# Rounding of the gained, turned tile in `turn_normalised` moved to the vector engine, and the first load of `x` moved to the GPSIMD queue

A Trainium2 kernel in raw Bass, reviewed for correctness before it was run.

## The reference

~~~python
import numpy as np
import jax
import jax.numpy as jnp
def _softmax(x, axis=-1):
    return jax.nn.softmax(x, axis=axis)
def _gelu(x):
    return jax.nn.gelu(x, approximate=True)
def _silu(x):
    return jax.nn.silu(x)
def _sigmoid(x):
    return jax.nn.sigmoid(x)
def _layernorm(x, axis=-1, eps=1e-05):
    m = jnp.mean(x, axis=axis, keepdims=True)
    v = jnp.var(x, axis=axis, keepdims=True)
    return (x - m) / jnp.sqrt(v + eps)
def _scatter_add(tgt, idx, src, axis=0):
    return tgt.at[idx].add(src)
def _segment_sum(src, seg, n):
    return jax.ops.segment_sum(src, seg, n)
kernel_name = 'mk_gps_d1_gnn_r8_ab5e6f'
def setup_inputs(seed: int=0):
    np.random.seed(seed)
    _w = jnp.asarray
    def _rec_inputs():
        import jax
        import jax.numpy as jnp
        _gk = jax.random.key(seed)
        x = -7.329e-05 + 0.9999 * jax.random.normal(jax.random.fold_in(_gk, 1), (1250, 512), jnp.float32)
        src = jax.random.randint(jax.random.fold_in(_gk, 2), (40000,), 0, 1250, jnp.int32)
        dst = jax.random.randint(jax.random.fold_in(_gk, 3), (40000,), 0, 1250, jnp.int32)
        _o = jnp.argsort(dst, stable=True)
        src = src[_o]
        dst = dst[_o]
        return (x, src, dst)
    x, src, dst = _rec_inputs()
    def _L0_gnn_setup():
        import jax, jax.numpy as jnp
        import numpy as np
        N_NODES = 12500
        N_EDGES = 37500
        def _gcn_conv(x, W, b, src, dst, n):
            h = x @ W
            loop = jnp.arange(n, dtype=src.dtype)
            s = jnp.concatenate([src, loop])
            d = jnp.concatenate([dst, loop])
            deg = jax.ops.segment_sum(jnp.ones(s.shape[0], dtype=x.dtype), d, num_segments=n)
            dinv = jnp.where(deg > 0, jax.lax.rsqrt(deg), jnp.zeros_like(deg))
            norm = dinv[s] * dinv[d]
            out = jax.ops.segment_sum(h[s] * norm[:, None], d, num_segments=n)
            return out + b
        key = jax.random.key(seed)
        ks = jax.random.split(key, 10)
        x = jax.random.normal(ks[0], (N_NODES, 512), dtype=jnp.float32)
        edge_index = jax.random.randint(ks[1], (2, N_EDGES), 0, N_NODES, dtype=jnp.int32)
        def lin(k, fan_in, fan_out):
            s = 1.0 / np.sqrt(fan_in)
            return jax.random.uniform(k, (fan_in, fan_out), jnp.float32, -s, s)
        W1 = lin(ks[2], 512, 256)
        b1 = jnp.zeros((256,), jnp.float32)
        W2 = lin(ks[3], 256, 128)
        b2 = jnp.zeros((128,), jnp.float32)
        W3 = lin(ks[4], 128, 128)
        b3 = jnp.zeros((128,), jnp.float32)
        s4 = 1.0 / np.sqrt(512)
        W4 = jax.random.uniform(ks[5], (512, 512), jnp.float32, -s4, s4)
        b4 = jax.random.uniform(ks[6], (512,), jnp.float32, -s4, s4)
        return {'x': x, 'W1': W1, 'b1': b1, 'W2': W2, 'b2': b2, 'W3': W3, 'b3': b3, 'W4': W4, 'b4': b4, 'edge_index': edge_index}
    _L0_gnn_all = _L0_gnn_setup()
    _L0_gnn_in = {k: v for k, v in _L0_gnn_all.items() if k in ('W1', 'b1', 'W2', 'b2', 'W3', 'b3', 'W4', 'b4')}
    del _L0_gnn_all
    def _L0_mix_setup():
        import jax, jax.numpy as jnp
        import numpy as np
        B, T, D = (4, 1024, 512)
        H, S = (8, 16)
        HD = D // H
        PRUNE_THRESH = 0.02
        key = jax.random.key(seed)
        ks = jax.random.split(key, 8)
        base_centers = jax.random.normal(ks[0], (H, S, HD), jnp.float32) * 0.3
        center_deltas = jax.random.normal(ks[1], (H, S, HD), jnp.float32) * 0.1
        log_scales = jnp.full((H, S), -0.5, jnp.float32) + 0.1 * jax.random.normal(ks[2], (H, S), jnp.float32)
        log_amps = jnp.full((H, S), -1.0, jnp.float32) + 0.1 * jax.random.normal(ks[3], (H, S), jnp.float32)
        movement_scale_param = jnp.array([0.05], jnp.float32)
        temperature = jnp.ones((1,), jnp.float32)
        qkv_w = jax.random.normal(ks[4], (3 * D, D), jnp.float32) * (1.0 / np.sqrt(D))
        out_w = jax.random.normal(ks[5], (D, D), jnp.float32) * (1.0 / np.sqrt(D))
        x = jax.random.normal(ks[6], (B, T, D), jnp.float32)
        return {'x': x, 'base_centers': base_centers, 'center_deltas': center_deltas, 'log_scales': log_scales, 'log_amps': log_amps, 'movement_scale_param': movement_scale_param, 'temperature': temperature, 'qkv_w': qkv_w, 'out_w': out_w}
    _L0_mix_all = _L0_mix_setup()
    _L0_mix_in = {k: v for k, v in _L0_mix_all.items() if k in ('base_centers', 'center_deltas', 'log_scales', 'log_amps', 'movement_scale_param', 'temperature', 'qkv_w', 'out_w')}
    del _L0_mix_all
    def _L0_ffn_setup():
        import jax, jax.numpy as jnp
        import numpy as np
        EPS = 1e-05
        TOP_K = 2
        def layer_norm(x, g, b):
            m = x.mean(-1, keepdims=True)
            v = ((x - m) ** 2).mean(-1, keepdims=True)
            return (x - m) / jnp.sqrt(v + EPS) * g + b
        key = jax.random.key(seed)
        ks = jax.random.split(key, 8)
        B, S, D, E, H = (8, 512, 512, 8, 256)
        x = jax.random.normal(ks[0], (B, S, D), dtype=jnp.float32)
        Wg = jax.random.normal(ks[1], (D, E), dtype=jnp.float32) * 0.02
        W1 = jax.random.normal(ks[2], (E, D, H), dtype=jnp.float32) * 0.02
        b1 = jnp.zeros((E, H), dtype=jnp.float32)
        W2 = jax.random.normal(ks[3], (E, H, D), dtype=jnp.float32) * 0.02
        b2 = jnp.zeros((E, D), dtype=jnp.float32)
        ln_g = jnp.ones((D,), dtype=jnp.float32)
        ln_b = jnp.zeros((D,), dtype=jnp.float32)
        out_g = jnp.ones((D,), dtype=jnp.float32)
        out_b = jnp.zeros((D,), dtype=jnp.float32)
        return {'x': x, 'Wg': Wg, 'W1': W1, 'b1': b1, 'W2': W2, 'b2': b2, 'ln_g': ln_g, 'ln_b': ln_b, 'out_g': out_g, 'out_b': out_b}
    _L0_ffn_all = _L0_ffn_setup()
    _L0_ffn_in = {k: v for k, v in _L0_ffn_all.items() if k in ('Wg', 'W1', 'b1', 'W2', 'b2', 'ln_g', 'ln_b', 'out_g', 'out_b')}
    del _L0_ffn_all
    return {'x': x, 'src': src, 'dst': dst, 'L0_gnn_W1': _L0_gnn_in['W1'], 'L0_gnn_b1': _L0_gnn_in['b1'], 'L0_gnn_W2': _L0_gnn_in['W2'], 'L0_gnn_b2': _L0_gnn_in['b2'], 'L0_gnn_W3': _L0_gnn_in['W3'], 'L0_gnn_b3': _L0_gnn_in['b3'], 'L0_gnn_W4': _L0_gnn_in['W4'], 'L0_gnn_b4': _L0_gnn_in['b4'], 'L0_mix_base_centers': _L0_mix_in['base_centers'], 'L0_mix_center_deltas': _L0_mix_in['center_deltas'], 'L0_mix_log_scales': _L0_mix_in['log_scales'], 'L0_mix_log_amps': _L0_mix_in['log_amps'], 'L0_mix_movement_scale_param': _L0_mix_in['movement_scale_param'], 'L0_mix_temperature': _L0_mix_in['temperature'], 'L0_mix_qkv_w': _L0_mix_in['qkv_w'], 'L0_mix_out_w': _L0_mix_in['out_w'], 'L0_ffn_Wg': _L0_ffn_in['Wg'], 'L0_ffn_W1': _L0_ffn_in['W1'], 'L0_ffn_b1': _L0_ffn_in['b1'], 'L0_ffn_W2': _L0_ffn_in['W2'], 'L0_ffn_b2': _L0_ffn_in['b2'], 'L0_ffn_ln_g': _L0_ffn_in['ln_g'], 'L0_ffn_ln_b': _L0_ffn_in['ln_b'], 'L0_ffn_out_g': _L0_ffn_in['out_g'], 'L0_ffn_out_b': _L0_ffn_in['out_b']}
def reference(x, src, dst, L0_gnn_W1, L0_gnn_b1, L0_gnn_W2, L0_gnn_b2, L0_gnn_W3, L0_gnn_b3, L0_gnn_W4, L0_gnn_b4, L0_mix_base_centers, L0_mix_center_deltas, L0_mix_log_scales, L0_mix_log_amps, L0_mix_movement_scale_param, L0_mix_temperature, L0_mix_qkv_w, L0_mix_out_w, L0_ffn_Wg, L0_ffn_W1, L0_ffn_b1, L0_ffn_W2, L0_ffn_b2, L0_ffn_ln_g, L0_ffn_ln_b, L0_ffn_out_g, L0_ffn_out_b):
    import jax
    import jax.numpy as jnp
    def _L0_gnn_ref(x, W1, b1, W2, b2, W3, b3, W4, b4, edge_index):
        import jax, jax.numpy as jnp
        import numpy as np
        N_NODES = 12500
        N_EDGES = 37500
        def _gcn_conv(x, W, b, src, dst, n):
            h = x @ W
            loop = jnp.arange(n, dtype=src.dtype)
            s = jnp.concatenate([src, loop])
            d = jnp.concatenate([dst, loop])
            deg = jax.ops.segment_sum(jnp.ones(s.shape[0], dtype=x.dtype), d, num_segments=n)
            dinv = jnp.where(deg > 0, jax.lax.rsqrt(deg), jnp.zeros_like(deg))
            norm = dinv[s] * dinv[d]
            out = jax.ops.segment_sum(h[s] * norm[:, None], d, num_segments=n)
            return out + b
        n = x.shape[0]
        src, dst = (edge_index[0], edge_index[1])
        x1 = jax.nn.relu(_gcn_conv(x, W1, b1, src, dst, n))
        x2 = jax.nn.relu(_gcn_conv(x1, W2, b2, src, dst, n))
        x3 = jax.nn.relu(_gcn_conv(x2, W3, b3, src, dst, n))
        xc = jnp.concatenate([x1, x2, x3], axis=1)
        return xc @ W4.T + b4
    def _L0_mix_ref(x, base_centers, center_deltas, log_scales, log_amps, movement_scale_param, temperature, qkv_w, out_w):
        import jax, jax.numpy as jnp
        import numpy as np
        B, T, D = (4, 1024, 512)
        H, S = (8, 16)
        HD = D // H
        PRUNE_THRESH = 0.02
        b, t, d = x.shape
        h, s, hd = base_centers.shape
        qkv = (x @ qkv_w.T).reshape(b, t, 3, h, hd)
        q, k, v = (qkv[:, :, 0], qkv[:, :, 1], qkv[:, :, 2])
        ms = jax.nn.sigmoid(movement_scale_param[0]) * 0.1
        centers = base_centers + center_deltas * ms
        scales = jnp.clip(jnp.exp(log_scales), 0.0001, 2.0)
        amps = jnp.exp(log_amps)
        eff_amps = amps * (amps > PRUNE_THRESH).astype(amps.dtype)
        inv_var = 0.5 / (scales ** 2 + 1e-08)
        c_sq = jnp.sum(centers ** 2, -1)
        def splat_weights(tok):
            d2 = jnp.sum(tok ** 2, -1)[..., None] + c_sq[None, None] - 2.0 * jnp.einsum('bthd,hsd->bths', tok, centers)
            return jnp.exp(-d2 * inv_var[None, None]) * eff_amps[None, None]
        qw = splat_weights(q)
        kw = splat_weights(k)
        temp = jnp.maximum(temperature[0], 0.1)
        logits = jnp.einsum('bihs,bjhs->bijh', qw, kw) / temp
        attn = jax.nn.softmax(logits, axis=2)
        out = jnp.einsum('bijh,bjhd->bihd', attn, v).reshape(b, t, d)
        return out @ out_w.T
    def _L0_ffn_ref(x, Wg, W1, b1, W2, b2, ln_g, ln_b, out_g, out_b):
        import jax, jax.numpy as jnp
        import numpy as np
        EPS = 1e-05
        TOP_K = 2
        def layer_norm(x, g, b):
            m = x.mean(-1, keepdims=True)
            v = ((x - m) ** 2).mean(-1, keepdims=True)
            return (x - m) / jnp.sqrt(v + EPS) * g + b
        xn = layer_norm(x, ln_g, ln_b)
        logits = jnp.einsum('bsd,de->bse', xn, Wg)
        probs = jax.nn.softmax(logits, axis=-1)
        top_p, top_i = jax.lax.top_k(probs, TOP_K)
        conf = top_p / top_p.sum(-1, keepdims=True)
        h = jax.nn.gelu(jnp.einsum('bsd,edh->bseh', xn, W1) + b1)
        o = jnp.einsum('bseh,ehd->bsed', h, W2) + b2
        sel = jnp.take_along_axis(o, top_i[..., None], axis=2)
        combined = jnp.einsum('bskd,bsk->bsd', sel, conf)
        return layer_norm(x + combined, out_g, out_b)
    edge_index = jnp.stack([src, dst])
    xn = _layernorm(x, axis=-1)
    x = x + _L0_gnn_ref(xn, L0_gnn_W1, L0_gnn_b1, L0_gnn_W2, L0_gnn_b2, L0_gnn_W3, L0_gnn_b3, L0_gnn_W4, L0_gnn_b4, edge_index) + _L0_mix_ref(xn[None], L0_mix_base_centers, L0_mix_center_deltas, L0_mix_log_scales, L0_mix_log_amps, L0_mix_movement_scale_param, L0_mix_temperature, L0_mix_qkv_w, L0_mix_out_w)[0]
    x = x + _L0_ffn_ref(_layernorm(x, axis=-1)[None], L0_ffn_Wg, L0_ffn_W1, L0_ffn_b1, L0_ffn_W2, L0_ffn_b2, L0_ffn_ln_g, L0_ffn_ln_b, L0_ffn_out_g, L0_ffn_out_b)[0]
    return x
_drawn_inputs = setup_inputs
def setup_inputs(seed=0):
    import zlib
    import numpy as np
    out = dict(_drawn_inputs(seed))
    spreads = {'L0_gnn_b1': (0.0, 0.297),
     'L0_gnn_b2': (0.0, 0.346),
     'L0_gnn_b3': (0.0, 0.368),
     'L0_ffn_b1': (0.0, 0.8),
     'L0_ffn_b2': (0.0, 0.1),
     'L0_ffn_ln_g': (1.0, 0.6),
     'L0_ffn_ln_b': (0.0, 0.501),
     'L0_ffn_out_g': (1.0, 0.2),
     'L0_ffn_out_b': (0.0, 0.1)}
    factors = {'L0_gnn_W2': 5.609, 'L0_gnn_W3': 5.787}
    for name, (base, spread) in spreads.items():
        noise = np.random.default_rng([zlib.crc32(name.encode()), seed]).standard_normal(out[name].shape)
        drawn = base * np.exp(spread * noise) if base else spread * noise
        out[name] = jnp.asarray(drawn.astype(out[name].dtype))
    for name, factor in factors.items():
        out[name] = (out[name] * factor).astype(out[name].dtype)
    return out
~~~

## The kernel before

This version passed the check below.

Parts that the change does not touch are left out, as marked.

~~~python
from contextlib import ExitStack
import concourse.bass as bass
from concourse import mybir
ALU = mybir.AluOpType
ACT = mybir.ActivationFunctionType
AX = mybir.AxisListType
F32 = mybir.dt.float32
F32R = mybir.dt.float32r
F16 = mybir.dt.float16
I32 = mybir.dt.int32
R = 125
DUO = 2
ROUND = 12582912.0
def tools(nc, ctx, phase):
    def sb(name, shape, dtype=F32):
        return ctx.enter_context(nc.sbuf_tensor(f"{phase}_{name}", shape, dtype))
    def banks(name, count):
        return ctx.enter_context(nc.psum_tensor(f"{phase}_{name}", [128, count, 512], F32))
    def sem(name):
        return ctx.enter_context(nc.semaphore(f"{phase}_{name}"))
    return sb, banks, sem
def cleared_semaphores(nc, ctx, phase):
# ... lines 23 to 26 left out
    def sem(name):
        taken.append(nc.alloc_semaphore(f"{phase}_{name}"))
# ... lines 29 to 31 left out
def adjacency(nc, src, dst, ident, zero_hot, adj, dinv):
# ... lines 33 to 38 left out
    with ExitStack() as ctx:
# ... lines 40 to 93 left out
        turn_groups = [(0, 4), (4, 8), (8, tiles)]
        @block.sync
        def _(sp):
            sp.dma_start(src_i[:, :], src.rearrange("(g e) -> g e", e=2 * DUO * R)).then_inc(edges_in, 16)
            sp.dma_start(dst_i[:, :], dst.rearrange("(g e) -> g e", e=2 * DUO * R)).then_inc(edges_in, 16)
        @block.gpsimd
        def _(pool):
            nc.gpsimd.iota(node_row[:, :], [[1, n_nodes]], base=0, channel_multiplier=0,
                           allow_small_or_imprecise_dtypes=True).then_inc(iotas, 1)
# ... lines 103 to 108 left out
            for b in range(tiles):
                own = rows[:, b % 3, b * R:(b + 1) * R]
                pool.wait_ge(counts_out, b + 1)
                nc.gpsimd.tensor_tensor(own, own, ident[0:R, 0:R], ALU.add).then_inc(loops_in, 1)
        @block.vector
# ... lines 114 to 177 left out
        def _(act):
# ... lines 179 to 182 left out
            def blocks_out(b):
                for n, (t0, t1) in enumerate(turn_groups):
                    act.wait_ge(block_turned, 3 * b + n + 1)
                    nc.scalar.copy(adj[:, t0:t1, b * R:(b + 1) * R],
                                   ps[0:R, 6 + (b + n) % 2, 0:(t1 - t0) * R].rearrange("p (t n) -> p t n", n=R)).then_inc(block_out, 1)
            for b in range(tiles):
# ... lines 189 to 255 left out
def turn_normalised(nc, name, x_tiles, ident, turned_hi, turned_lo, eps, gain=None, offset=None, known=None,
                    rows_in=None):
    tiles = x_tiles.shape[1]
    width = x_tiles.shape[2]
    blocks = width // 128
    with ExitStack() as ctx:
        sb, banks, sem = tools(nc, ctx, name)
        stats = sb("stats", [R, 2, 6])
        moments = sb("moments", [R, tiles, 2]) if known is None else known
        root = sb("root", [R, tiles])
        scale = sb("scale", [R, tiles])
        eps_col = sb("eps_col", [R, 1])
        unit = sb("unit", [R, 2, width])
        affine = sb("affine", [128, 2, blocks * R])
        gains = sb("gains", [128, 2, blocks])
        ps = banks("ps", 2)
        eps_in = sem("eps_in")
        stats_ready = sem("stats_ready")
        moments_ready = sem("moments_ready")
        root_ready = sem("root_ready")
        scale_ready = sem("scale_ready")
        unit_ready = sem("unit_ready")
        turned = sem("turned")
        hi_ready = sem("hi_ready")
        lo_ready = sem("lo_ready")
        gains_in = sem("gains_in")
        affine_ready = sem("affine_ready")
        block = ctx.enter_context(nc.Block())
        def turned_view(n):
            return ps[:, n % 2, 0:blocks * R].rearrange("p (k n) -> p k n", n=R)
        @block.sync
        def _(sp):
            for n, row in enumerate((gain, offset)):
                if row is not None:
                    sp.dma_start(gains[:, n, :], row.rearrange("(k p) -> p k", p=128),
                                 allow_slow_non_contiguous=True).then_inc(gains_in, 16)
        @block.gpsimd
        def _(pool):
            nc.gpsimd.memset(eps_col[:, :], eps).then_inc(eps_in, 1)
        @block.vector
        def _(dve):
            if rows_in is not None:
                dve.wait_ge(rows_in, 16)
            for t in range(tiles if known is None else 0):
                if t >= 2:
                    dve.wait_ge(moments_ready, t - 1)
                nc.vector.bn_stats(stats[:, t % 2, :], x_tiles[:, t, :]).then_inc(stats_ready, 1)
                dve.wait_ge(stats_ready, t + 1)
                nc.vector.bn_aggr(moments[:, t, :], stats[:, t % 2, :]).then_inc(moments_ready, 1)
            dve.wait_ge(root_ready, 1)
            nc.vector.reciprocal(scale[:, :], root[:, :]).then_inc(scale_ready, 1)
            dve.wait_ge(scale_ready, 1)
            for t in range(tiles + 1):
                if t < tiles:
                    if t >= 2:
                        dve.wait_ge(turned, t - 1)
                    nc.vector.tensor_scalar(unit[:, t % 2, :], x_tiles[:, t, :], moments[:, t, 0:1], scale[:, t:t + 1],
                                            ALU.subtract, ALU.mult).then_inc(unit_ready, 1)
                if t >= 1:
                    n = t - 1
                    at = slice(n * R, (n + 1) * R)
                    dve.wait_ge(hi_ready, n + 1)
                    whole = turned_view(n) if gain is None else affine[:, n % 2, :].rearrange("p (k n) -> p k n", n=R)
                    nc.vector.tensor_tensor(turned_lo[:, :, at], whole, turned_hi[:, :, at].bitcast(F32),
                                            ALU.subtract).then_inc(lo_ready, 1)
        @block.scalar
        def _(act):
            if known is None:
                act.wait_ge(moments_ready, tiles)
            act.wait_ge(eps_in, 1)
            nc.scalar.activation(root[:, :], moments[:, :, 1], ACT.Sqrt, bias=eps_col[:, 0:1]).then_inc(root_ready, 1)
            for t in range(tiles):
                act.wait_ge(turned, t + 1)
                whole = turned_view(t)
                if gain is not None:
                    act.wait_ge(gains_in, 32)
                    if t >= 2:
                        act.wait_ge(lo_ready, t - 1)
                    whole = affine[:, t % 2, :].rearrange("p (k n) -> p k n", n=R)
                    for k in range(blocks):
                        last = nc.scalar.activation(whole[:, k, :], turned_view(t)[:, k, :], ACT.Identity,
                                                    scale=gains[:, 0, k:k + 1], bias=gains[:, 1, k:k + 1])
                    last.then_inc(affine_ready, 1)
                    act.wait_ge(affine_ready, t + 1)
                nc.scalar.copy(turned_hi[:, :, t * R:(t + 1) * R], whole).then_inc(hi_ready, 1)
        @block.tensor
        def _(pe):
            for t in range(tiles):
                pe.wait_ge(unit_ready, t + 1)
                if t >= 2:
                    pe.wait_ge(lo_ready, t - 1)
                for k in range(blocks):
                    last = nc.tensor.transpose(turned_view(t)[:, k, :], unit[:, t % 2, k * 128:(k + 1) * 128],
                                               ident[0:R, 0:R])
                last.then_inc(turned, 1)
def spans(width, step):
    return [(a, min(a + step, width)) for a in range(0, width, step)]
def graph_layers(nc, turned_hi, turned_lo, adj, dinv, weights, biases, kept):
    n_nodes = adj.shape[2]
    tiles = n_nodes // R
    chunks = spans(n_nodes, 500)
    sizes = [tuple(w.shape) for w in weights]
    with ExitStack() as ctx:
        sb, banks, sem = tools(nc, ctx, "graph")
        w1 = sb("w1", [128, sizes[0][0] // 128, sizes[0][1]])
        w1_hi = sb("w1_hi", [128, sizes[0][0] // 128, sizes[0][1]], F32R)
        w1_lo = sb("w1_lo", [128, sizes[0][0] // 128, sizes[0][1]], F32R)
        w2 = sb("w2", [128, sizes[1][0] // 128, sizes[1][1]])
        w3 = sb("w3", [128, sizes[2][0] // 128, sizes[2][1]])
        bias = sb("bias", [128, 4])
        projected = sb("projected", [R, tiles, sizes[0][1]])
        ps = banks("ps", 8)
        w1_in = sem("w1_in")
        w_in = sem("w_in")
        w1_part = sem("w1_part")
        rows_done = sem("rows_done")
        rows_out = sem("rows_out")
        gathered = sem("gathered")
        kept_ready = sem("kept_ready")
        block = ctx.enter_context(nc.Block())
        layers = [(None, 4, None, 2, 0), (w2, 2, 0, 1, 2), (w3, 1, 2, 1, 3)]
        @block.sync
        def _(sp):
            sp.dma_start(w1[:, :, :], weights[0].rearrange("(k p) n -> p k n", p=128)).then_inc(w1_in, 16)
            sp.dma_start(w2[:, :, :], weights[1].rearrange("(k p) n -> p k n", p=128)).then_inc(w_in, 16)
            sp.dma_start(w3[:, :, :], weights[2].rearrange("(k p) n -> p k n", p=128)).then_inc(w_in, 16)
            at = 0
            for b in biases:
                m = b.shape[0] // 128
                sp.dma_start(bias[:, at:at + m], b.rearrange("(m p) -> p m", p=128),
# ... lines 386 to 416 left out
        def _(pe):
# ... lines 418 to 421 left out
            for n in range(3):
# ... lines 423 to 426 left out
                for t in range(tiles):
# ... lines 428 to 431 left out
                    for k in range(depth):
                        if n:
                            last = nc.tensor.matmul(to, kept[:, source + k, at], w[:, k, :],
                                                    start=(k == 0), stop=(k == depth - 1))
                        else:
                            nc.tensor.matmul(to, turned_hi[:, k, at], w1_hi[:, k, :], start=(k == 0), stop=False)
                            nc.tensor.matmul(to, turned_hi[:, k, at], w1_lo[:, k, :], start=False, stop=False)
                            last = nc.tensor.matmul(to, turned_lo[:, k, at], w1_hi[:, k, :],
                                                    start=False, stop=(k == depth - 1))
# ... lines 441 to 453 left out
PAIR = 128
CODES = 64
def splat_constants(nc, a, ident, center_hi, center_lo, columns, part_mask, head_sum, inv_temp):
    heads, splats, depth = a["base_centers"].shape
    pairs = heads // 2
    with ExitStack() as ctx:
# ... lines 460 to 494 left out
        @block.gpsimd
        def _(pool):
            for tile in (base, delta):
                nc.gpsimd.memset(tile[:, :, :], 0.0)
# ... lines 499 to 501 left out
            nc.gpsimd.memset(head_sum[:, :].bitcast(F32), 0.0).then_inc(cleared, 1)
            pool.wait_ge(cleared, 1)
            for h in range(2):
                at = CODES * h
# ... lines 506 to 509 left out
            last.then_inc(cleared, 1)
        @block.sync
        def _(sp):
            sp.wait_ge(cleared, 1)
# ... lines 514 to 576 left out
def attention(nc, a, center_hi, center_lo, columns, part_mask, head_sum, inv_temp, ident, x_hi, x_lo, attended):
# ... lines 578 to 596 left out
    for i, step in enumerate(maxima):
        opening += [step] + (prepare[q_and_k + i // 3:][:1] if i % 3 == 0 and i // 3 < len(prepare) - q_and_k else [])
    head_count = len(prepare) + len(maxima)
    pair_count = len(prepare) + 2 * len(maxima)
    def side_steps(more):
        number = 0
        plan = []
        for h in range(2):
            first = (3, 3 * tiles // 2 - 2)[h]
            left = (prepare[:q_and_k], prepare[q_and_k:])[h] if more else []
            for n in range(slots):
                steps = []
# ... lines 609 to 619 left out
    with ExitStack() as ctx:
# ... lines 621 to 662 left out
        def bank(number, in_loop):
            return (number + (head_count if in_loop else 0)) % 2
        def back(n):
            return 1 if n < 2 else 2
        def pair_of_banks(first, rows):
            return ps[0:rows, first:first + 2, 0:quarter]
# ... lines 669 to 671 left out
        def turned_w(at_bank):
            return ps[:, at_bank, :].rearrange("p (k n) -> p k n", n=128)
        @block.sync
        def _(sp):
            def load(n):
# ... lines 677 to 703 left out
        @block.gpsimd
        def _(pool):
            nc.gpsimd.memset(q_stack[:, :, :].bitcast(F32), 0.0).then_inc(s["ready"], 1)
            nc.gpsimd.memset(k_stack[:, :].bitcast(F32), 0.0).then_inc(s["ready"], 1)
            nc.gpsimd.memset(v_hi[:, :, :, :].bitcast(F32), 1.0).then_inc(s["ready"], 1)
            nc.gpsimd.memset(v_lo[:, :, :, :].bitcast(F32), 0.0).then_inc(s["ready"], 1)
            for half in range(2):
                pool.sem_inc(stored[half], 16)
            def own(n):
                nc.gpsimd.tensor_copy(own_hi[:, :], center_hi[:, bass.ds(n, 1), :].rearrange("p a n -> p (a n)").bitcast(F32))
                nc.gpsimd.tensor_copy(own_lo[:, :], center_lo[:, bass.ds(n, 1), :].rearrange("p a n -> p (a n)").bitcast(F32))
                nc.gpsimd.tensor_copy(own_cols[:, :], columns[:, :, bass.ds(n, 1)].rearrange("p c a -> p (c a)")).then_inc(s["own_in"], 1)
            def head_v(h):
                nc.gpsimd.tensor_copy(v_hi[:, :, h, 0:depth], v_next_hi[:, :, h, :].bitcast(F32))
                nc.gpsimd.tensor_copy(v_lo[:, :, h, 0:depth], v_next_lo[:, :, h, :].bitcast(F32)).then_inc(s["v_in"], 1)
            pool.wait_ge(s["ready"], 4)
            own(0)
            pool.wait_ge(s["side_free"], opening.index(prepare[-1]) + 1)
            head_v(0)
            head_v(1)
            last_turn = max(number for slot in head_steps(1, True) for number, kind, _ in slot if kind == "v_turn")
            with pool.Fori(0, pairs - 1) as p:
                pool.wait_ge(s["weights_parted"], p * 6 + 6)
                own(p + 1)
                pool.wait_ge(s["side_free"], first_number(p) + last_turn + 1)
                for h in range(2):
                    pool.wait_ge(s["mix_step"], (p * 2 + h + 1) * slots)
                    pool.sem_inc(s["v_freed"], 1)
                    head_v(h)
        @block.vector
        def _(dve):
# ... lines 735 to 743 left out
            def side(step, first, n, head, in_loop, started):
                number, kind, i = step
                held = bank(number, in_loop)
                a0, a1 = parts[i] if kind in ("q", "k", "v", "q_dist", "k_dist") else (0, 0)
                if (kind, i) in scalar_order:
                    dve.wait_ge(s["side_scaled"], n * len(scalar_order) + scalar_order.index((kind, i)) + 1)
# ... lines 750 to 760 left out
                elif kind in ("q_dist", "k_dist"):
                    m = 0 if kind == "q_dist" else 1
                    if started:
                        dve.wait_ge(*((s["q_in"], n * 2) if m == 0 else (s["k_next_in"], n * 3)))
                    nc.vector.tensor_scalar(weight_amp[:, m, a0:a1], weight[:, i % 2, 0:a1 - a0], own_cols[:, 2 + m:3 + m], None,
                                            ALU.mult).then_inc(s["side_free"], 1)
# ... lines 767 to 826 left out
        def _(act):
            def side(step, first, n, in_loop, started):
# ... lines 829 to 834 left out
                if kind == "w":
                    nc.scalar.copy(w_hi[:, i, :, :], turned_w(held)).then_inc(s["side_scaled"], 1)
                elif kind in ("q", "k"):
                    at = n * 6 + (0 if kind == "q" else 3) + i
                    nc.scalar.copy(side_hi[:, a0:a1], ps[:, held, 0:a1 - a0])
                    if kind == "k" or i >= 2:
                        act.wait_ge(s["squares_ready"], at - (1 if i == 1 or i == 2 else 0))
                    nc.scalar.activation(square[:, i % 2, 0:a1 - a0], ps[:, held, 0:a1 - a0], ACT.Square).then_inc(s["side_scaled"], 1)
                elif kind in ("q_dist", "k_dist"):
# ... lines 844 to 846 left out
                elif kind == "v_turn":
                    t0, t1 = v_groups[i]
                    if started:
                        act.wait_ge(s["v_in"], n * 2)
                    nc.scalar.copy(v_next_hi[:, t0:t1, :, :], turned_v(held, i)).then_inc(s["side_scaled"], 1)
            def mix_out(p, h, half):
                act.wait_ge(s["mix_step"], (p * 2 + h) * slots + (half + 1) * tiles)
                act.wait_ge(stored[half], (p * 2 + h + 1) * 16)
                nc.scalar.copy(mixed[:, half, :].rearrange("p (a n) -> p a n", a=2), pair_of_banks(6, depth + 1)).then_inc(s["mixed_out"], 1)
            def one_pair(p, more):
                for h in range(2):
                    for n in range(slots):
# ... lines 859 to 865 left out
                        if n >= 3 or h == 1:
                            act.wait_ge(s["mix_step"], at - back(n))
                        nc.scalar.copy(prob_hi[:, n % 3, :], prob[:, n % 2, :]).then_inc(s["prob_hi_ready"], 1)
                        if n == 0 and h == 1:
                            mix_out(p, 0, 1)
# ... lines 871 to 883 left out
        def _(pe):
            def side(step, first, n, head, h, in_loop):
# ... lines 886 to 901 left out
                elif kind in ("q_dist", "k_dist"):
                    pe.wait_ge(s["own_in"], n + 1)
                    pe.wait_ge(s["squares_ready"], n * 6 + (1 if kind == "q_dist" else 4) + i)
                    products = ((own_hi, side_hi), (own_lo, side_hi), (own_hi, side_lo), (head_sum, square_hi), (head_sum, square_lo))
                    for m, (w, x) in enumerate(products):
# ... lines 907 to 973 left out
            one_pair(pairs - 1, False)
def combine(nc, x, attended, inverses, graph_w, graph_b, out_w, ident, kept, x_tiles, unit, unit_moments, eps):
    tiles, width = x_tiles.shape[1], x_tiles.shape[2]
    n_nodes = kept.shape[2]
# ... lines 978 to 981 left out
    with ExitStack() as ctx:
# ... lines 983 to 1005 left out
        def _(sp):
            for h in range(heads_n):
                sp.dma_start(sums[cuts * h:cuts * (h + 1), :], attended[h, depth, :].rearrange("(c n) -> c n", c=cuts)).then_inc(s["sums_in"], 16)
            for n in range(2 * blocks):
# ... lines 1010 to 1013 left out
                if n == 0:
                    sp.dma_start(x_tiles[:, :, :], x.rearrange("(t p) n -> p t n", p=R)).then_inc(s["x_in"], 16)
                    sp.dma_start(offset[:, :], graph_b.partition_broadcast(R)).then_inc(s["offset_in"], 16)
                if n == blocks - 1:
                    sp.wait_ge(s["inverse_ready"], 1)
                    sp.dma_start(inverses.rearrange("h (c n) -> (h c) n", c=cuts), inverse[:, :]).then_inc(s["inverse_stored"], 16)
        @block.gpsimd
        def _(pool):
            def load_heads(k):
                for h in range(2):
                    rows = slice(depth * h, depth * (h + 1))
                    pool.dma_start(heads[rows, k % 2, :], attended[2 * k + h, 0:depth, 0:n_nodes]).then_inc(heads_in[k % 2], 16)
                pool.wait_ge(s["inverse_stored"], 16)
                for h in range(2):
                    rows = slice(depth * h, depth * (h + 1))
                    pool.dma_start(total[rows, k % 2, :],
                                   inverses[2 * k + h, 0:n_nodes].partition_broadcast(depth)).then_inc(heads_in[k % 2], 16)
            nc.gpsimd.memset(eps_col[:, :], eps).then_inc(s["eps_in"], 1)
            load_heads(0)
            load_heads(1)
            pool.wait_ge(s["x_in"], 16)
            pool.wait_ge(s["offset_in"], 16)
            for t in range(tiles):
                nc.gpsimd.tensor_tensor(x_tiles[:, t, :], x_tiles[:, t, :], offset[:, :], ALU.add).then_inc(s["offset_added"], 1)
            for k in range(2, blocks):
                pool.wait_ge(s["lo_ready"], blocks + k - 1)
                load_heads(k)
        @block.vector
        def _(dve):
# ... lines 1043 to 1051 left out
            for k in range(blocks):
                dve.wait_ge(s["hi_ready"], k + 1)
                nc.vector.tensor_tensor(part_lo[:, k, :], kept[:, k, :], part_hi[:, k, :].bitcast(F32),
                                        ALU.subtract).then_inc(s["lo_ready"], 1)
            for n in range(blocks, 2 * blocks):
                w_low(n)
            for k in range(blocks):
                dve.wait_ge(heads_in[k % 2], 64 * (k // 2 + 1))
                nc.vector.tensor_tensor(heads[:, k % 2, :], heads[:, k % 2, :], total[:, k % 2, :], ALU.mult).then_inc(s["divided"], 1)
                dve.wait_ge(s["hi_ready"], blocks + k + 1)
                nc.vector.tensor_tensor(part_lo[:, blocks + k, :], heads[:, k % 2, :], part_hi[:, blocks + k, :].bitcast(F32),
                                        ALU.subtract).then_inc(s["lo_ready"], 1)
# ... lines 1064 to 1069 left out
            def finish_unit(t):
                dve.wait_ge(s["root_ready"], t + 1)
                link(nc.vector.reciprocal(scale[:, t:t + 1], root[:, t:t + 1]))
                link(nc.vector.tensor_scalar(unit[:, t, :], x_tiles[:, t, :], moments[:, t, 0:1], scale[:, t:t + 1],
                                             ALU.subtract, ALU.mult))
                link(nc.vector.bn_stats(stats[:, 1, :], unit[:, t, :]))
                link(nc.vector.bn_aggr(unit_moments[:, t, :], stats[:, 1, :]))
            for t in range(tiles):
                dve.wait_ge(s["summed"], t + 1)
                nc.vector.tensor_tensor(x_tiles[:, t, :], ps[0:R, 2 + t % early, :], x_tiles[:, t, :], ALU.add).then_inc(s["tile_out"], 1)
                dve.wait_ge(s["tile_out"], t + 1)
                link(nc.vector.bn_stats(stats[:, 0, :], x_tiles[:, t, :]))
                nc.vector.bn_aggr(moments[:, t, :], stats[:, 0, :]).then_inc(s["moments_ready"], 1)
                if t >= 1:
# ... lines 1084 to 1087 left out
        def _(act):
            def w_high(n):
                act.wait_ge(s["raw_turned"], n + 1)
                w, o = divmod(n, blocks)
                nc.scalar.copy(w_hi[:, w, :, o * 128:(o + 1) * 128], ps[:, n % 2, :].rearrange("p (k n) -> p k n", n=128)).then_inc(s["w_hi_ready"], 1)
            for n in range(blocks):
                w_high(n)
            for k in range(blocks):
                nc.scalar.copy(part_hi[:, k, :], kept[:, k, :]).then_inc(s["hi_ready"], 1)
            for n in range(blocks, 2 * blocks):
                w_high(n)
            for k in range(blocks):
                act.wait_ge(s["divided"], k + 1)
                nc.scalar.copy(part_hi[:, blocks + k, :], heads[:, k % 2, :]).then_inc(s["hi_ready"], 1)
            act.wait_ge(s["eps_in"], 1)
            for t in range(tiles):
# ... lines 1104 to 1106 left out
        def _(pe):
# ... lines 1108 to 1140 left out
            for t in range(early, tiles):
                pe.wait_ge(s["tile_out"], t - early + 1)
                for k in range(2 * blocks):
                    products(t, k)
def normalise(nc, name, x_tiles, out_tiles, eps, gain=None, offset=None, residual=None, out=None):
    tiles, width = x_tiles.shape[1], x_tiles.shape[2]
    with ExitStack() as ctx:
        sb, banks, sem = tools(nc, ctx, name)
# ... lines 1149 to 1156 left out
        block = ctx.enter_context(nc.Block())
        @block.sync
        def _(sp):
            if gain is not None:
                sp.dma_start(rows[:, 0, :], gain.partition_broadcast(R)).then_inc(s["rows_in"], 16)
                sp.dma_start(rows[:, 1, :], offset.partition_broadcast(R)).then_inc(s["rows_in"], 16)
                for t in range(tiles):
                    sp.wait_ge(s["finished"], t + 1)
                    sp.dma_start(out[t * R:(t + 1) * R, :], x_tiles[:, t, :]).then_inc(s["stored"], 16)
                sp.wait_ge(s["stored"], 16 * tiles)
        @block.gpsimd
        def _(pool):
            nc.gpsimd.memset(eps_col[:, :], eps).then_inc(s["eps_in"], 1)
            if gain is not None:
                pool.wait_ge(s["rows_in"], 32)
                for t in range(tiles):
                    pool.wait_ge(s["gained"], t + 1)
                    nc.gpsimd.tensor_tensor(x_tiles[:, t, :], out_tiles[:, t, :], rows[:, 1, :], ALU.add).then_inc(s["shifted"], 1)
        @block.vector
        def _(dve):
            for t in range(tiles):
                if t >= 2:
                    dve.wait_ge(s["moments_ready"], t - 1)
                nc.vector.bn_stats(stats[:, t % 2, :], x_tiles[:, t, :]).then_inc(s["stats_ready"], 1)
                dve.wait_ge(s["stats_ready"], t + 1)
                nc.vector.bn_aggr(moments[:, t, :], stats[:, t % 2, :]).then_inc(s["moments_ready"], 1)
# ... lines 1183 to 1185 left out
            for t in range(tiles):
                nc.vector.tensor_scalar(out_tiles[:, t, :], x_tiles[:, t, :], moments[:, t, 0:1], scale[:, t:t + 1],
                                        ALU.subtract, ALU.mult).then_inc(s["unit_ready"], 1)
                if gain is not None:
                    dve.wait_ge(s["rows_in"], 32)
                    dve.wait_ge(s["unit_ready"], t + 1)
                    nc.vector.tensor_tensor(out_tiles[:, t, :], out_tiles[:, t, :], rows[:, 0, :], ALU.mult).then_inc(s["gained"], 1)
                    if t >= 1:
                        dve.wait_ge(s["shifted"], t)
                        nc.vector.tensor_tensor(x_tiles[:, t - 1, :], x_tiles[:, t - 1, :], residual[:, t - 1, :], ALU.add).then_inc(s["finished"], 1)
            if gain is not None:
                dve.wait_ge(s["shifted"], tiles)
                nc.vector.tensor_tensor(x_tiles[:, tiles - 1, :], x_tiles[:, tiles - 1, :], residual[:, tiles - 1, :], ALU.add).then_inc(s["finished"], 1)
        @block.scalar
        def _(act):
# ... lines 1201 to 1203 left out
def gate(nc, x_hi, x_lo, w_gate, b2, ident, unit, share, mixed):
# ... lines 1205 to 1207 left out
    with ExitStack() as ctx:
# ... lines 1209 to 1233 left out
        block = ctx.enter_context(nc.Block())
        @block.sync
        def _(sp):
            sp.dma_start(w[:, :, :], w_gate.rearrange("(k p) e -> p k e", p=128)).then_inc(s["w_in"], 16)
            sp.dma_start(bias[:, :], b2).then_inc(s["bias_in"], 16)
        @block.gpsimd
        def _(pool):
            nc.gpsimd.iota(number[:, :, :], [[0, tiles], [1, experts]], base=0, channel_multiplier=0,
                           allow_small_or_imprecise_dtypes=True).then_inc(s["numbers"], 1)
# ... lines 1243 to 1311 left out
def experts_mix(nc, x_hi, x_lo, w1, b1, w2, share, mixed):
# ... lines 1313 to 1317 left out
    with ExitStack() as ctx:
# ... lines 1319 to 1334 left out
        parts = k2 * len(chunks)
        @block.sync
        def _(sp):
            for name, amount in (("w1_lo_ready", 1), ("w2_lo_ready", 1), ("act_ready", parts)):
# ... lines 1339 to 1348 left out
        def _(dve):
# ... lines 1350 to 1354 left out
            def expert(e, last):
# ... lines 1356 to 1359 left out
                for m in range(k2):
                    for c, (a, b) in enumerate(chunks):
# ... lines 1362 to 1365 left out
                        nc.vector.tensor_tensor(act_lo[:, m, a:b], act_f[:, m, a:b], act_hi[:, m, a:b].bitcast(F32), ALU.subtract).then_inc(s["act_lo_ready"], 1)
                if not last:
                    split_w1(e + 1)
                for t in range(tiles):
                    dve.wait_ge(s["output"], e * tiles + (t + 1))
                    nc.vector.scalar_tensor_tensor(out=mixed[:, t, :], in0=ps[0:R, 6 + t % 2, :],
                                                   scalar=share[:, t, e:e + 1] if last else share[:, t, bass.ds(e, 1)],
                                                   in1=mixed[:, t, :], op0=ALU.mult, op1=ALU.add).then_inc(s["added"], 1)
                dve.wait_ge(s["added"], e * tiles + 2 * tiles)
            dve.sem_inc(s["added"], tiles)
            split_w1(0)
            with dve.Fori(0, experts - 1) as e:
                expert(e, last=False)
            expert(experts - 1, last=True)
        @block.scalar
        def _(act):
            act.sem_inc(s["act_lo_ready"], parts)
            with act.Fori(0, experts) as e:
                act.wait_ge(s["bias_in"], e * 16 + 16)
                for m in range(k2):
                    for c, (a, b) in enumerate(chunks):
                        n = m * len(chunks) + c
                        act.wait_ge(s["projected"], e * parts + (n + 1))
                        act.wait_ge(s["act_lo_ready"], e * parts + (n + 1))
                        nc.scalar.activation(act_f[:, m, a:b], ps[:, 3 * m + c, 0:b - a], ACT.Gelu_apprx_tanh,
                                             bias=bias[:, m:m + 1]).then_inc(s["act_ready"], 1)
        @block.tensor
        def _(pe):
            with pe.Fori(0, experts) as e:
                pe.wait_ge(s["w1_lo_ready"], e + 2)
                for m in range(k2):
                    for c, (a, b) in enumerate(chunks):
                        n = m * len(chunks) + c
                        pe.wait_ge(s["act_ready"], e * parts + (n + 1))
                        for k in range(k1):
                            for i, (w, x) in enumerate(((w1_hi, x_hi), (w1_hi, x_lo), (w1_lo, x_hi))):
                                last = nc.tensor.matmul(ps[:, n, 0:b - a], w[:, k, m * 128:(m + 1) * 128], x[:, k, a:b],
                                                        start=(k == 0 and i == 0), stop=(k == k1 - 1 and i == 2))
                        last.then_inc(s["projected"], 1)
                pe.wait_ge(s["w2_lo_ready"], e + 2)
                for t in range(tiles):
                    at = slice(t * R, (t + 1) * R)
                    chunk = [c for c, (a, b) in enumerate(chunks) if a <= t * R < b][0]
                    pe.wait_ge(s["act_lo_ready"], e * parts + (parts + (k2 - 1) * len(chunks) + chunk + 1))
                    pe.wait_ge(s["added"], e * tiles + (tiles + t - 1))
                    for k in range(k2):
                        for i, (h, w) in enumerate(((act_hi, w2_hi), (act_hi, w2_lo), (act_lo, w2_hi))):
                            last = nc.tensor.matmul(ps[0:R, 6 + t % 2, :], h[:, k, at], w[:, k, :],
                                                    start=(k == 0 and i == 0), stop=(k == k2 - 1 and i == 2))
                    last.then_inc(s["output"], 1)
def constants(nc, ident, zero_hot, x, x_tiles, x_in):
    with ExitStack() as ctx:
        sb, banks, sem = tools(nc, ctx, "constants")
        zeroed = sem("zeroed")
        block = ctx.enter_context(nc.Block())
        @block.sync
        def _(sp):
            sp.dma_start(x_tiles[:, :, :], x.rearrange("(t p) n -> p t n", p=R)).then_inc(x_in, 16)
        @block.gpsimd
        def _(pool):
            nc.gpsimd.memset(ident[:, :], 0.0).then_inc(zeroed, 1)
            nc.gpsimd.memset(zero_hot[:, :], 0.0)
            pool.wait_ge(zeroed, 1)
            nc.gpsimd.affine_select(out=ident[:, :], in_=ident[:, :], compare_op=ALU.not_equal, fill=1.0,
                                    base=0, pattern=[[-1, 128]], channel_multiplier=1)
def graph_transformer(nc, a, out):
    n_nodes, width = a["x"].shape
    tiles = n_nodes // R
    blocks = width // 128
    heads, _, depth = a["L0_mix_base_centers"].shape
    experts = a["L0_ffn_W1"].shape[0]
    padded = (n_nodes + 7) // 8 * 8
    eps = 1e-5
    attended = nc.dram_tensor("attended", (heads, depth + 1, padded), F32, kind="Internal").ap()
    inverses = nc.dram_tensor("inverses", (heads, padded), F32, kind="Internal").ap()
    mix = {k[len("L0_mix_"):]: v for k, v in a.items() if k.startswith("L0_mix_")}
    with ExitStack() as ctx:
        sb, banks, sem = tools(nc, ctx, "layer")
        ident = sb("ident", [128, 128])
        with ExitStack() as first:
            sb, banks, sem = tools(nc, first, "mixers")
            kept = sb("kept", [128, blocks, n_nodes])
            with ExitStack() as own:
                sb, banks, sem = tools(nc, own, "inputs")
                x_hi = sb("x_hi", [128, blocks, n_nodes], F32R)
                x_lo = sb("x_lo", [128, blocks, n_nodes], F32R)
                splat = [sb("center_hi", [128, heads // 2, 128], F32R), sb("center_lo", [128, heads // 2, 128], F32R),
                         sb("columns", [128, 4, heads // 2]), sb("part_mask", [128, 2]), sb("head_sum", [128, 128], F32R),
                         sb("inv_temp", [R, 1])]
                with ExitStack() as graph:
                    sb, banks, sem = tools(nc, graph, "edges")
                    zero_hot = sb("zero_hot", [R, 512], F16)
                    x_tiles = sb("x_tiles", [R, tiles, width])
                    adj = sb("adj", [R, tiles, n_nodes])
                    dinv = sb("dinv", [R, tiles])
                    x_in = sem("x_in")
                    constants(nc, ident, zero_hot, a["x"], x_tiles, x_in)
                    splat_constants(nc, mix, ident, *splat)
                    turn_normalised(nc, "norm1", x_tiles, ident, x_hi, x_lo, eps, rows_in=x_in)
                    adjacency(nc, a["src"], a["dst"], ident, zero_hot, adj, dinv)
                    graph_layers(nc, x_hi, x_lo, adj, dinv, [a[f"L0_gnn_W{n}"] for n in (1, 2, 3)],
                                 [a[f"L0_gnn_b{n}"] for n in (1, 2, 3)], kept)
                attention(nc, mix, *splat, ident, x_hi, x_lo, attended)
            second = ctx.enter_context(ExitStack())
            sb, banks, sem = tools(nc, first, "residual")
            x_new = sb("x_new", [R, tiles, width])
# ... lines 1472 to 1485 left out
INPUTS = (["x", "src", "dst"] + [f"L0_gnn_{w}{n}" for n in (1, 2, 3, 4) for w in "Wb"]
# ... lines 1487 to 1489 left out
def kernel(**inputs):
# ... lines 1491 to 1495 left out
    args = {name[3:]: nc.dram_tensor(name, v.shape, mybir.dt.from_np(v.dtype), kind="ExternalInput").ap()
            for name, v in arrays.items()}
    out = nc.dram_tensor("out_0", inputs["x"].shape, F32, kind="ExternalOutput").ap()
# ... lines 1499 to 1501 left out
~~~

## The change

When a gain and an offset are given, the scalar engine now only applies them and signals `affine_ready`. The vector engine then makes both the rounded high part and the low remainder, which relieves the scalar engine of one copy and one wait on its own output per tile. The path without a gain keeps its scalar copy straight out of PSUM. The load of `x` in `constants` is issued from the GPSIMD queue ahead of the memsets, leaving the sync queue free for the loads that follow.

~~~diff
--- before.py
+++ after.py
@@ -313,8 +313,11 @@
                                             ALU.subtract, ALU.mult).then_inc(unit_ready, 1)
                 if t >= 1:
                     n = t - 1
                     at = slice(n * R, (n + 1) * R)
+                    if gain is not None:
+                        dve.wait_ge(affine_ready, n + 1)
+                        nc.vector.tensor_copy(turned_hi[:, :, at], affine[:, n % 2, :].rearrange("p (k n) -> p k n", n=R)).then_inc(hi_ready, 1)
                     dve.wait_ge(hi_ready, n + 1)
                     whole = turned_view(n) if gain is None else affine[:, n % 2, :].rearrange("p (k n) -> p k n", n=R)
                     nc.vector.tensor_tensor(turned_lo[:, :, at], whole, turned_hi[:, :, at].bitcast(F32),
                                             ALU.subtract).then_inc(lo_ready, 1)
@@ -335,10 +338,10 @@
                     for k in range(blocks):
                         last = nc.scalar.activation(whole[:, k, :], turned_view(t)[:, k, :], ACT.Identity,
                                                     scale=gains[:, 0, k:k + 1], bias=gains[:, 1, k:k + 1])
                     last.then_inc(affine_ready, 1)
-                    act.wait_ge(affine_ready, t + 1)
-                nc.scalar.copy(turned_hi[:, :, t * R:(t + 1) * R], whole).then_inc(hi_ready, 1)
+                else:
+                    nc.scalar.copy(turned_hi[:, :, t * R:(t + 1) * R], whole).then_inc(hi_ready, 1)
         @block.tensor
         def _(pe):
             for t in range(tiles):
                 pe.wait_ge(unit_ready, t + 1)
@@ -1417,13 +1420,11 @@
     with ExitStack() as ctx:
         sb, banks, sem = tools(nc, ctx, "constants")
         zeroed = sem("zeroed")
         block = ctx.enter_context(nc.Block())
-        @block.sync
-        def _(sp):
-            sp.dma_start(x_tiles[:, :, :], x.rearrange("(t p) n -> p t n", p=R)).then_inc(x_in, 16)
         @block.gpsimd
         def _(pool):
+            pool.dma_start(x_tiles[:, :, :], x.rearrange("(t p) n -> p t n", p=R)).then_inc(x_in, 16)
             nc.gpsimd.memset(ident[:, :], 0.0).then_inc(zeroed, 1)
             nc.gpsimd.memset(zero_hot[:, :], 0.0)
             pool.wait_ge(zeroed, 1)
             nc.gpsimd.affine_select(out=ident[:, :], in_=ident[:, :], compare_op=ALU.not_equal, fill=1.0,
~~~

## The check

The check is the build for the chip, then a run in the instruction-level simulator with its race detector on. The run must end, and the outputs must be finite and agree with the reference within bounds. The ways it can end:

A. it passes
B. a data race: two accesses to the same memory (SBUF, PSUM or DRAM) that nothing orders, a PSUM bank conflict among them
C. a semaphore race: a wait that different increments can meet, or an increment or clear that is not ordered with a wait and can change what the wait sees
D. deadlock or hang: instructions wait on each other for ever, whether the build finds the cycle, the simulator stops, or the run times out
E. NaN or inf turns up in an output or on the way
F. wrong values: finite, but they differ from the reference by more than the check allows
G. a read of memory that was never written or still holds another tile's data, or an access out of bounds
H. the build refuses the kernel: no space, an operand or instruction that the hardware rules do not allow, or a check of the builder such as low-precision accumulation
I. the chip stops the program with an error

## The review, before the run

**`affine` (two slots).** ScalarE writes slot `t % 2` with `blocks` activations, and only the last carries `last.then_inc(affine_ready, 1)`. VectorE reads the slot after `dve.wait_ge(affine_ready, n + 1)`, twice: in the new `tensor_copy` and in the subtraction. One signal on the last activation is enough, because ScalarE finishes in order. The old code relied on the same thing when its copy read all blocks after that one count.

For reuse, ScalarE waits `act.wait_ge(lo_ready, t - 1)` for `t >= 2`. That count means the subtraction of tile `t-2` is done. The copy of `t-2` is done too, since the subtraction waits for `hi_ready`. Both readers are covered.

**Dropping `act.wait_ge(affine_ready, t + 1)`.** ScalarE no longer reads `affine`, so it needs no direct wait on its own write: before it rewrites the slot, its wait for `lo_ready` covers that write through VectorE's wait for `affine_ready`. It may run into tile `t+1`, but that uses the other slot and the other PSUM bank.

**`turned_hi` and `hi_ready`.** With a gain, only VectorE writes and counts. Without one, only ScalarE does. The two branches test the same `gain`, so no call has two incrementers. VectorE's read after its own write is held by `dve.wait_ge(hi_ready, n + 1)`, which the new code keeps.

**PSUM `ps[:, t % 2]`.** PE rewrites a bank after `lo_ready >= t - 1`. The chain is: ScalarE's reads of tile `t-2`, `affine_ready`, VectorE's copy, `hi_ready`, the subtraction, `lo_ready`, then PE. VectorE does not touch PSUM on the gained path, so no bank has a new reader. The path without a gain is unchanged.

**Deadlock, with ten tiles.** In trip `t`, VectorE needs `turned >= t-1`, then `affine_ready >= t`.
- Tile `t-1`'s activations need `turned >= t` and `lo_ready >= t-2`.
- That transpose needs `unit_ready >= t`, given in trip `t-1`, and `lo_ready >= t-2`, which counts tile `t-3` and was given in trip `t-2`.
- Everything comes from earlier trips. In trip 10 only the tail runs, waiting for `affine_ready >= 10`, and ScalarE gives exactly ten.

**Shapes and dtype.** Both sides of the copy are `[128, blocks, R]`. The destination is F32R and the source F32, so the output conversion rounds as ScalarE's copy did. VectorE already writes F32R here in `turned_lo`, and GPSIMD copies F32 into the F32R `v_hi`. The destination keeps its F32R type, so the later matmuls still see a rounded producer. The remainder is still `whole - turned_hi`, so the numerics should not move.

**The load of `x`.** `pool.dma_start(x_tiles...)` still adds 16 to `x_in`, and `norm1` still has `dve.wait_ge(rows_in, 16)` before its first read. Only VectorE reads `x_tiles` in the phases shown. Nothing writes `x_tiles` in between, and the tensor stays allocated until the `edges` context ends, well after that wait. The memsets behind the DMA touch `ident` and `zero_hot` only, and `zeroed` still orders the memset of `ident` before `affine_select`.

There is no transpose, so software descriptors suit it. `combine` already issues DMAs from this queue. The load has 125 × 10 = 1250 runs of 2 KiB. The Trainium skill's DMA page says the engine count divides the slowest dimension, with a trn2 exception for some software copies. So 125 rows give 5 engines or 16, which is about 250 or 80 descriptors per engine.

That page also puts each ring on 16 partitions of the 16 KiB carveout. That is 256 KiB of 16-byte descriptors for each of the read and write sides over all engines, so about 250 or 80 per engine likely fit.

**Block ends.** The last subtraction was already left to the end of the block before the change. The last `affine` write and the last copy are both waited for by VectorE.

**Least trust.** The descriptor demand of the `x` load on the GPSIMD queue deserves the least trust, since it has far more runs than the loads of `combine` on that queue. Next comes F32R rounding in VectorE's `tensor_copy`, whose other likely uses are in lines left out. Neither shows a fault.

Chances: A 92%, B 2%, C 1%, D 1%, E 0.5%, F 1%, G 0.5%, H 1.5%, I 0.5%.

Forecast: A

## The result

The version passed the check.

## Which parts matter

Each of these was run through the same check:

- the change without its part at lines 317 to 317 (from `dve.wait_ge(hi_ready, n + 1)`) of the kernel before: deadlocked ("DeadlockException: Deadlock detected! / simulate(): machine quiescent with 17 timeline(s) still parked — deadlock: /   core 0 I-8687: parked on SemWait { wait: SyncWait { sync_type: semaphore, id: 178, ant_name: Some("norm3_hi_ready"), wait_mode: sem_ge_imm, wait_value: Some(1), wait_reg: None }, receive_overhead_ns: 7 }")
- the change without its part at lines 339 to 340 (from `act.wait_ge(affine_ready, t + 1)`) of the kernel before: failed with a data race ("RaceCondition: Single-core race (core 0) / WRITE(mixture_f_hi) without proper synchronization with prior op WRITE(mixture_f_hi) which is DVE instruction #1565, but this WRITE is only synchronized with DVE instructions through #1563. / Prior Instruction I-8687 : DVE TensorCopy wait:S[norm3_affine_ready]>=1 out=[dt.float32r@mixture_f_hi_set:[[5000, 128], [1250, 4], [1, 125]]] in=[dt.float32@norm3_affine_set:[[1000, 128], [1, 500]]]  update:S[norm3_hi_ready]++1")
- the change without its part at lines 1421 to 1426 (from `@block.sync`) of the kernel before: passed the check

## Why

The change has two independent halves. Moving the high-part copy in `turn_normalised` works because the writer and its signal move together. Moving the load of `x` does not affect the outcome.

**One writer of `turned_hi` and one source of `hi_ready` per call.** With a gain, VectorE runs `dve.wait_ge(affine_ready, n + 1)`, then the new `tensor_copy`, which ends in `.then_inc(hi_ready, 1)`. ScalarE's copy now sits under `else:`, so it runs only without a gain. Both sides test the same `gain`. Two of the runs with a part left out show that neither half of this move stands alone.

Without the VectorE copy, the run deadlocks. The waiter is VectorE in trip `t = 1`: after `unit` of tile 1 it reaches `dve.wait_ge(hi_ready, n + 1)` with `n = 0`. This matches the parked wait on `norm3_hi_ready` with value 1. Below it in the code, ScalarE's loop for tile 0 runs the activations, signals `affine_ready` and moves on, since the copy that counted `hi_ready` is in the other branch. No instruction with a gain adds to `hi_ready`, so no holder exists that could release it.

Without the ScalarE edit, both engines write the same tile. The detector names `WRITE(mixture_f_hi)` against a VectorE `TensorCopy` that waits for `norm3_affine_ready` to reach 1, which makes it the copy of `n = 0`. ScalarE's copy of that tile waits for the same count and for nothing that follows VectorE's copy.

The numbers agree, if waits are not numbered separately. VectorE issues `unit` of tile 0, `unit` of tile 1, then the copy. If the copy is #1565, `unit` of tile 0 is #1563, and that is what ScalarE knows of through `turned`. Such a version would also count `hi_ready` twice per tile, so a wait could be met early; the run stopped at the race and does not show that.

**The two slots of `affine`.** VectorE is now their only reader. ScalarE rewrites a slot only after `act.wait_ge(lo_ready, t - 1)`, which counts the subtraction of tile `t - 2`. The copy of that tile comes before it through `hi_ready`. Signalling `lo_ready` before the subtraction's read had ended would break this; not run.

**VectorE reading its own write.** The subtraction reads `turned_hi` right after VectorE wrote it. The kept `dve.wait_ge(hi_ready, n + 1)` orders the two. The Trainium skill's "VectorE: DVE Perf Modes" says consecutive Vector instructions without a semaphore can read stale data. Dropping this wait was not run.

**PSUM `ps`.** VectorE does not read `ps` when there is a gain. PE reuses a bank after `pe.wait_ge(lo_ready, t - 1)`, and that count now follows ScalarE's reads through `affine_ready`, the copy and the subtraction.

**The load of `x`.** It still adds 16 to `x_in`, and `dve.wait_ge(rows_in, 16)` still stands before `norm1`'s first read. With the load back on the sync queue the check also passes, so this half neither helps nor harms it.

The evidence does not settle whether the change is faster, nor how close the values come to the bounds. It does not show the two engines' F32R rounding compared bit for bit.

## On a chip

The Trainium skill's "Debugging Trainium Hangs" lists too many descriptors for the carveout on the Pool queue as a cause of hangs; the `x` load has about 1250 runs of 2 KiB. The review's estimate says they fit, but that is arithmetic and not a measurement. Nothing shown tells whether VectorE's copy into F32R rounds on the chip exactly as ScalarE's copy did.

## The review in hindsight

The forecast was right. The deciding step was the check that each branch has one writer and one incrementer: "The two branches test the same `gain`, so no call has two incrementers." Two of the three runs with a part left out fail at exactly that pairing, one by a missing signal and one by a second writer. The trip count of `affine_ready` and `lo_ready` closed the deadlock question as well.

The runs do not show the ranking to be wrong. The review gave the least trust to the descriptor demand of the `x` load and found no fault there; the check passes with either queue. The handover of `hi_ready` is where half an edit breaks the kernel; the review judged the whole edit there, rightly, and did not say what either half alone would do.

## What to carry to other kernels

When a write moves from one engine to another, check that its semaphore increment moves with it and that the old writer is gone in the same branches. Adding the new writer alone gave a data race here, and removing the old one alone gave a deadlock on the first wait for `hi_ready`. After the move, follow the buffer's release back through the new reader, because reuse of the slot has to wait for that engine's reads. Where the new engine reads its own write, keep the semaphore wait between the two instructions.
